# A change to a kernel

A Trainium2 kernel in raw Bass. Each change is traced through the code before it is run; then its result is given, and at the end why.

## The inputs

From the reference program:

~~~python
kernel_name = 'mk_gnn_preln_d4_gnn_r8_1b7988'
~~~

The reference program's inputs, by name, type and shape:

~~~text
x: float32 [6250, 128]
src: int32 [106250]
dst: int32 [106250]
edge_attr_128: float32 [106250, 128]
L0_gnn_W: float32 [128, 128]
L0_gnn_a: float32 [256]
L1_gnn_W1_w: float32 [128, 128]
L1_gnn_W1_b: float32 [128]
L1_gnn_W2_w: float32 [128, 128]
L1_gnn_W2_b: float32 [128]
L1_gnn_Watt_w: float32 [128, 128]
L1_gnn_Watt_b: float32 [128]
L1_gnn_a: float32 [256, 1]
L2_gnn_W_pre: float32 [128, 128]
L2_gnn_b_pre: float32 [128]
L2_gnn_W_conv: float32 [3, 128, 128]
L2_gnn_b_conv: float32 [3, 128]
L2_gnn_W_upd: float32 [3, 256, 128]
L2_gnn_b_upd: float32 [3, 128]
L3_gnn_W_f: float32 [384, 128]
L3_gnn_b_f: float32 [128]
L3_gnn_W_s: float32 [384, 128]
L3_gnn_b_s: float32 [128]
~~~

## The kernel

This version passes the check below. Parts that the changes do not touch are left out, as marked.

~~~python
from contextlib import ExitStack
import concourse.bass as bass
from concourse import mybir
F32 = mybir.dt.float32
BF16 = mybir.dt.bfloat16
I32 = mybir.dt.int32
ALU = mybir.AluOpType
ACT = mybir.ActivationFunctionType
AX = mybir.AxisListType
RMAX = bass.bass_isa.ReduceOp.max
P = 128
N = 6250
E = 106250
D = 128
BLKS = -(-N // P)
# ... lines 16 to 43 left out
SPAN = 4
GRPS = -(-BLKS // SPAN)
NEAR = (0, 1, -1)
# ... lines 47 to 52 left out
LATE = 4 * BLKS
# ... lines 54 to 59 left out
SLAB = NB * 131 + 36
# ... lines 61 to 79 left out
class BlockWords:
    def __init__(self, nc, eng, table, lag):
        self.nc, self.eng, self.table, self.lag = nc, eng, table, lag
    def words(self, s, n):
        return self.nc.values_load_multi_w_load_instructions(
            self.table[0:1, bass.ds(s - self.lag, n)], engines=[self.eng.engine], min_val=0, max_val=0x3F3F3F3F,
            skip_runtime_bounds_check_because="a word holds four numbers below 64")[1]
# ... lines 87 to 94 left out
def hold_wait(eng, passed):
    eng.sem_inc(passed, 1)
def gnn(nc, io, out):
    with ExitStack() as ctx:
        def sb(name, shape, dt=F32):
            return ctx.enter_context(nc.sbuf_tensor(name, shape, dt))
# ... lines 101 to 114 left out
        slab_b = sb("slab_b", [P, SLAB])
# ... lines 116 to 125 left out
        lane_bf = sb("lane_bf", [P, P], BF16)
# ... lines 127 to 132 left out
        spare = [sb(f"spare{n}", [P, U * P]) for n in range(3)]
        tri = spare[1][:, P:2 * P]
        late = sb("late", [P, GRPS * LATE + 4 * GRPS * len(NEAR)])
# ... lines 136 to 138 left out
        by_dst = {"count": BATCHES, "idx": sb("dst_idx", [P, TILES], I32), "lo": sb("dst_lo", [P, TILES]),
                  "words": sb("dst_words", [1, BATCHES], I32), "same": sb("dst_same", [P, TILES]),
                  "noloop": late[:, 0:TILES], "edge": sb("dst_edge", [P, TILES], I32)}
# ... lines 142 to 146 left out
        adjacency = dram("adjacency", [GRPS * ITEMS // KEEP, P, KEEP * SPAN * P], BF16)
# ... lines 148 to 159 left out
        def constants():
            made = sem("c_made")
            with nc.Block() as block:
                @block.gpsimd
                def _(pool):
# ... lines 165 to 168 left out
                    pool.iota(lane_bf[:], pattern=[[1, P]], base=0, channel_multiplier=0,
# ... lines 170 to 184 left out
        def sort_views(home):
            work = slab_b
# ... lines 187 to 201 left out
        pick = spare[2][:, 0:P]
# ... lines 203 to 210 left out
        def lanes_of(sp, lanes, edges, loaded):
            for a, b in ((0, 112), (112, P - 1)):
                sp.dma_start(lanes[a:b, :], edges[a * COLS:b * COLS].rearrange("(p c) -> p c", c=COLS)
                             ).then_inc(loaded, 16)
            sp.dma_start(lanes[P - 1:P, 0:LASTROW], edges[(P - 1) * COLS:E].rearrange("(p c) -> p c", p=1)
# ... lines 216 to 226 left out
        def sort_sources(chunks):
            v = sort_views(slab_a)
            dst_i, src_i, dst_blk = v["key"], v["nbr"], v["blk"]
            col = lambda n: slab_b[:, n * COLS:(n + 1) * COLS]
# ... lines 231 to 255 left out
            with ExitStack() as local, nc.Block() as block:
# ... lines 257 to 303 left out
                def _(dve):
                    count = [0]
                    def link(ins):
                        count[0] += 1
                        ins.then_inc(chain, 1)
                        dve.wait_ge(chain, count[0])
# ... lines 310 to 330 left out
                    for b in range(HALF):
# ... lines 332 to 334 left out
                        dve.tensor_scalar(spot, src_blk, float(b), 0.0, ALU.is_equal, ALU.add,
# ... lines 336 to 361 left out
                    blocks_in = slice(0, BLKS)
# ... lines 363 to 380 left out
                    for c in range(CHUNKS0):
                        n = min(2 * CHUNK0, GROUPS - c * 2 * CHUNK0)
                        js = slice(c * 2 * CHUNK0, c * 2 * CHUNK0 + n)
                        h = hit[:, 0:n * BUCKETS].rearrange("p (j b) -> p j b", b=BUCKETS)
                        over = lambda a: a[:, 0:BUCKETS].unsqueeze(1).to_broadcast([P, n, BUCKETS])
                        link(dve.tensor_tensor(h, group_no[:, js].unsqueeze(2).to_broadcast([P, n, BUCKETS]),
# ... lines 387 to 396 left out
                        dve.sem_inc(placed, 1)
# ... lines 398 to 404 left out
                    link(dve.tensor_tensor(by_src["same"][:, 1:TILES0], tb[:, 1:TILES0], tb[:, 0:TILES0 - 1],
                                           ALU.is_equal))
# ... lines 407 to 413 left out
                def _(pe):
# ... lines 415 to 423 left out
                    pe.matmul(bas[:, 0:BLKS], number[0:BLKS, 1:2].to_broadcast([BLKS, P]),
# ... lines 425 to 450 left out
        def place_edges(tag, key_in, nbr_in, home, order, with_loops, pool_program=None):
# ... lines 452 to 462 left out
            with ExitStack() as local, nc.Block() as block:
# ... lines 464 to 483 left out
                def _(dve):
                    def body(dve):
                        count = [0]
                        def link(ins):
                            count[0] += 1
                            ins.then_inc(chain, 1)
                            dve.wait_ge(chain, count[0])
                        rec = v["record"]
                        def find_windows():
# ... lines 493 to 499 left out
                            dve.sem_inc(counted, 1)
# ... lines 501 to 521 left out
                            dve.sem_inc(counted, 1)
# ... lines 523 to 529 left out
                            for n, near in enumerate(NEAR):
                                link(dve.scalar_tensor_tensor(start_of, apart, -float(near), begun, ALU.is_equal, ALU.mult))
# ... lines 532 to 537 left out
                            link(dve.scalar_tensor_tensor(in_order[:, :], tot[:, 5:6], 0.0, fits[:, :],
                                                          ALU.is_equal, ALU.mult))
                        def low_numbers():
                            link(dve.tensor_single_scalar(v["int2"], v["key"], P - 1, ALU.bitwise_and))
                            link(dve.tensor_scalar(v["scan"], v["blk"], float(BLKS), -1000.0, ALU.is_equal, ALU.mult))
# ... lines 543 to 567 left out
                        def count_step(s, r):
                            if past(s, 2):
                                dve.wait_ge(masked, s - 1)
                            dve.tensor_scalar(v[("mask", "pos")[r]], v["blk"], lane[:, bass.ds(s, 1)], 0.0,
                                              ALU.is_equal, ALU.add, accum_out=cnt[:, bass.ds(s, 1)]).then_inc(masked, 1)
# ... lines 573 to 578 left out
                        if with_loops:
                            link(dve.scalar_tensor_tensor(fits[:, :], tot[:, 3:4], 0.0, fits[:, :],
                                                          ALU.is_equal, ALU.mult))
# ... lines 582 to 593 left out
                        if with_loops:
# ... lines 595 to 597 left out
                            link(dve.tensor_scalar(number(6), part[0:BUCKETS, :], float(BLKS - 1), float(2 * ROWS),
                                                   ALU.is_equal, ALU.mult))
# ... lines 600 to 628 left out
                        link(dve.tensor_tensor(order["same"][:, 1:TILES], tb[:, 1:TILES], tb[:, 0:TILES - 1],
                                               ALU.is_equal))
# ... lines 631 to 644 left out
                        def place_pair(i):
                            done = i * 6 + counts
                            pair = [(i * 2 + u, v[("mask", "mask2")[u]], v[("scan", "scan2")[u]]) for u in range(2)]
                            for u, (b, mask, scan) in enumerate(pair):
                                if past(i, 1):
                                    dve.wait_ge(masked, done - 1 + u)
                                dve.tensor_scalar(mask, v["blk"], lane[:, bass.ds(b, 1)], None, ALU.is_equal
# ... lines 652 to 672 left out
                        with dve.If(is_in_order(dve) == 0):
                            low_numbers()
                            link(dve.tensor_tensor(v["mask"], v["key"], v["nbr"], ALU.is_equal))
# ... lines 676 to 685 left out
                def _(pe):
                    def body(pe):
# ... lines 688 to 698 left out
                        if with_loops:
# ... lines 700 to 703 left out
                            weight_of = bucket[0:BUCKETS, 6:7].to_broadcast([BUCKETS, P])
# ... lines 705 to 709 left out
                        pe.matmul(bas[:, 0:BUCKETS], start[0:BUCKETS, 2:3].to_broadcast([BUCKETS, P]),
# ... lines 711 to 718 left out
                        if with_loops:
                            pe.wait_ge(counted, 6)
                            pe.matmul(bas[:, 128:128 + BUCKETS], bucket[0:BUCKETS, 2:3].to_broadcast([BUCKETS, P]),
# ... lines 722 to 763 left out
        scatter_rec = spare[0][:, 0:SR * SU * REC].rearrange("p (s n) -> p s n", s=SR)
        scatter_slot = spare[1][:, 0:SR * SU].bitcast(I32).rearrange("p (s n) -> p s n", s=SR)
# ... lines 766 to 813 left out
        def load_orders():
            got, rowed, widened, turned, named = (sem(f"ls_{n}") for n in ("got", "rowed", "widened", "turned", "named"))
            raw = slab_b[:, 0:TILES * REC]
            words = raw.rearrange("p (t w) -> p t w", w=REC)
            packs = -(-TILES0 // P)
            packed, loose = slab_b[:, 0:packs * P].bitcast(I32), slab_b[:, packs * P:2 * packs * P]
            whole, low = (slab_b[:, n * packs * P:n * packs * P + TILES0].bitcast(I32) for n in (2, 3))
# ... lines 821 to 825 left out
            with ExitStack() as local, nc.Block() as block:
# ... lines 827 to 860 left out
                def _(dve):
                    with dve.If(is_in_order(dve) == 1):
# ... lines 863 to 881 left out
                        dve.tensor_tensor(loop, ends[0][:, 0:TILES], nbr, ALU.is_equal).then_inc(named, 1)
# ... lines 883 to 898 left out
        def load_weights(pool_program=None):
            got, multiplied = sem("w_got"), sem("w_multiplied")
            w0 = slab_b[:, 0:128]
            w1t = slab_b[:, 128:256]
            a01 = slab_b[:, 256:260]
            cols = slab_b[:, 260:264]
            wct = slab_b[:, 512:896].rearrange("p (n f) -> p n f", f=D)
            top = slab_b[:, 896:1280].rearrange("p (n f) -> p n f", f=D)
            filled = sem("w_filled")
            with ExitStack() as local, nc.Block() as block:
# ... lines 909 to 914 left out
                for n in range(3):
                    loads += [(wct[:, n, :], io["wconv_t"][n]), (top[:, n, :], io["wupd"][n, 0:D, :]),
                              (weights[f"own{n}"][:, :], io["wupd"][n, D:2 * D, :]),
                              (biases[f"u{n}"][:, :], io["bupd"][n:n + 1, :].to_broadcast([P, D]))]
# ... lines 919 to 921 left out
                loads += [(biases["l1"][:, 0:D], io["b1"].to_broadcast([P, D])),
                          (biases["l1w2"][:, :], io["b2"].to_broadcast([P, D])),
                          (biases["pre"][:, :], io["bpre"].to_broadcast([P, D])),
                          (biases["td"][:, 0:D], io["bf"].to_broadcast([P, D])),
                          (biases["td"][:, D:2 * D], io["bs"].to_broadcast([P, D]))]
# ... lines 927 to 931 left out
                def _(pe):
# ... lines 933 to 935 left out
                    pe.matmul(ps[1][:, 2:4], cols[:, 0:1].to_broadcast([P, P]), a01[:, 2:4], start=True, stop=True)
                    for n in range(3):
                        pe.matmul(ps[2 + n][:, 0:D], wct[:, n, :], top[:, n, :], start=True, stop=True)
                        last = pe.matmul(ps[2 + n][:, D:2 * D], cols[:, 1 + n:2 + n].to_broadcast([P, P]),
# ... lines 940 to 957 left out
        def norm(tag, pool_program=None):
            chain, rooted = sem(f"{tag}_chain"), sem(f"{tag}_rooted")
            sq = blocks(slab_b)
            mean, var, std, inv = (stats[:, i, :] for i in range(4))
            wide = lambda a: a.unsqueeze(2).to_broadcast([P, a.shape[1], D])
            halves = (slice(0, NB // 2), slice(NB // 2, NB))
# ... lines 964 to 969 left out
                    def link(ins):
                        count[0] += 1
                        ins.then_inc(chain, 1)
                        dve.wait_ge(chain, count[0])
# ... lines 974 to 991 left out
        def dense(tag, sources, mats, bias, width, target=None, target2=None, table=None, relu=False,
# ... lines 993 to 1003 left out
            with ExitStack() as local, nc.Block() as block:
# ... lines 1005 to 1050 left out
                def _(dve):
                    def body(dve):
                        def step(q, r):
# ... lines 1054 to 1059 left out
                            for dst, at, w in halves:
                                if bias is None:
                                    last = dve.tensor_copy(dst, op[r][:, :, at:at + w])
                                else:
                                    last = dve.tensor_tensor(dst, op[r][:, :, at:at + w],
                                                             bias[:, at:at + w].unsqueeze(1).to_broadcast([P, DB, w]),
# ... lines 1066 to 1070 left out
                            if own_column is not None:
                                last = dve.tensor_tensor(own[:, bass.ds(q * DB, DB)], op[r][:, :, own_column],
                                                         bias[:, own_column:own_column + 1].to_broadcast([P, DB]),
# ... lines 1074 to 1129 left out
                        for k in range(U):
                            pool.indirect_dma_start(
                                out=place[:, r, k, :], out_offset=None, in_=table,
                                in_offset=bass.IndirectOffsetOnAxis(
                                    ap=stage_idx[:, half * ARING + r, k:k + 1], axis=0)
                            ).then_inc(got[r], 16)
            pairs_of_turns = order["count"] // (ARING * TURNS)
            fetch(0, 0)
            turns(0, True, False)
            with pool.Fori(1, pairs_of_turns - 1) as i:
                turns(i * TURNS, False, False)
            turns((pairs_of_turns - 1) * TURNS, False, True)
        def arrived(eng, got, s, r, per):
            ring = len(got)
            eng.wait_ge(got[r], (s // ring + 1) * per if isinstance(s, int) else (s - r) // ring * per + per)
        class Windows:
            def __init__(self):
                self.got, self.chain, self.ready, self.turned, self.taken = (
                    sem(f"wn_{n}") for n in ("got", "chain", "ready", "turned", "taken"))
                self.raw = slab_a[:, 0:WINDOWS * P].bitcast(I32)
                self.src, self.dst, self.part_i = (slab_a[:, (WINDOWS + 8 * n) * P:(WINDOWS + 8 * n + 8) * P] for n in range(3))
                self.pieces = [(c, min(8, WINDOWS - c)) for c in range(0, WINDOWS, 8)]
            def load(self, pool):
                rows_of = grouped
                for c in range(WINDOWS):
                    pool.indirect_dma_start(
                        out=self.raw[:, c * P:(c + 1) * P], out_offset=None, in_=rows_of,
                        in_offset=bass.IndirectOffsetOnAxis(ap=win_idx[:, c:c + 1], axis=0)).then_inc(self.got, 16)
            def groups(self, c, n):
                return [g for g in range(GRPS) if c <= 2 * g < min(c + n, 25)]
            def on_vector(self, dve, banks):
                count = [0]
                taken = [0]
                def link(ins):
                    count[0] += 1
                    ins.then_inc(self.chain, 1)
                    dve.wait_ge(self.chain, count[0])
                def take(out, turned):
                    taken[0] += 1
# ... lines 1169 to 1174 stand in the diff
                        src, dst = self.src[:, 0:width * P], self.dst[:, 0:width * P]
                        part_i = self.part_i[:, 0:width * P].bitcast(I32)
                        if n:
                            dve.wait_ge(self.turned, taken[0])
                        link(dve.tensor_scalar(part_i, w, 21, 63, ALU.logical_shift_right, ALU.bitwise_and))
                        link(dve.tensor_scalar(src, part_i, float(P), None, ALU.mult))
                        link(dve.tensor_single_scalar(part_i, w, 255, ALU.bitwise_and))
                        link(dve.tensor_tensor(src, part_i, src, ALU.add))
                        link(dve.tensor_scalar(part_i, w, 8, 8191, ALU.logical_shift_right, ALU.bitwise_and))
                        link(dve.tensor_tensor(dst, part_i, src, ALU.is_equal))
                        link(dve.scalar_tensor_tensor(dst, dst, 1000.0, part_i, ALU.mult, ALU.add))
                        columns = lambda a: a.rearrange("p (c w) -> p c w", w=P)
                        link(dve.tensor_tensor(columns(dst), columns(dst), win_base[:, c:c + width].unsqueeze(2)
                                               .to_broadcast([P, width, P]), ALU.subtract))
                        link(dve.tensor_scalar(src, src, win_base[:, 28:29], None, ALU.subtract))
                        dve.sem_inc(self.ready, 1)
                        for g in self.groups(c, width):
                            bank = banks[g % 2][:].rearrange("p k e -> p (k e)").rearrange("p (e s) -> p e s", s=64)
                            out = pair_numbers(g).rearrange("p i e -> p e i")
                            if g < GRPS - 1:
# ... lines 1195 to 1202 stand in the diff
                        for h in range(2):
                            turned = banks[n % 2][:].rearrange("p k e -> p (k e)")[:, h * P:(h + 1) * P]
                            dve.tensor_copy(near_numbers(0)[:, n, 4 * h + first:4 * h + SPAN],
                                            turned[:, first + near:SPAN + near])
                            dve.tensor_copy(near_numbers(slice(1, GRPS - 1))[:, :, n, 4 * h:4 * h + SPAN],
                                            turned[:, SPAN + near:BLKS - 1 + near].rearrange("p (g j) -> p g j", j=SPAN))
                            last = dve.tensor_copy(near_numbers(GRPS - 1)[:, n, 4 * h:4 * h + 1],
                                                   turned[:, BLKS - 1 + near:BLKS + near])
                        last.then_inc(self.taken, 1)
            def on_tensor(self, pe, banks):
                with pe.If(is_in_order(pe) == 1):
                    count = 0
                    for n, (c, width) in enumerate(self.pieces):
                        pe.wait_ge(self.ready, n + 1)
                        for g in self.groups(c, width):
                            bank = banks[g % 2][:].rearrange("p k e -> p (k e)")
                            if g > 1:
                                pe.wait_ge(self.taken, g - 1)
                            for h, numbers in enumerate((self.src, self.dst)):
                                for u in range(2 if g < GRPS - 1 else 1):
                                    at = 2 * g + u - c
                                    last = pe.transpose(bank[:, (2 * h + u) * P:(2 * h + u + 1) * P],
                                                        numbers[:, at * P:(at + 1) * P], ident[:])
                            last.then_inc(self.turned, 1)
                    pe.wait_ge(self.taken, GRPS)
                    for n in range(len(NEAR)):
                        if n >= 2:
                            pe.wait_ge(self.taken, GRPS + n)
                        for h, numbers in enumerate((self.src, self.dst)):
                            at = 25 + n - self.pieces[-1][0]
                            last = pe.transpose(banks[n % 2][:].rearrange("p k e -> p (k e)")[:, h * P:(h + 1) * P],
                                                numbers[:, at * P:(at + 1) * P], ident[:])
                        last.then_inc(self.turned, 1)
        late_bf = late[:, :].bitcast(BF16)
        def pair_numbers(g):
            return late_bf[:, g * 2 * LATE:(g + 1) * 2 * LATE].rearrange("p (i e) -> p i e", e=8)
        def near_numbers(g):
            return late_bf[:, GRPS * 2 * LATE:].rearrange("p (g n e) -> p g n e", n=len(NEAR), e=8)[:, g]
        def attention(tag, table, order, own, sums, floor_at_zero, maxima=None, prelude=None):
            mask_ready, scored, leaky = sem(f"{tag}_mask"), sem(f"{tag}_scored"), sem(f"{tag}_leaky")
            positive, passed = sem(f"{tag}_positive"), sem(f"{tag}_dve_passed")
            shift, chain, probs = sem(f"{tag}_shift"), sem(f"{tag}_chain"), sem(f"{tag}_probs")
            turned, copied, mixed = sem(f"{tag}_turned"), sem(f"{tag}_copied"), sem(f"{tag}_mixed")
            merged, cleared = sem(f"{tag}_merged"), sem(f"{tag}_cleared")
            ring = rings[:, 0:ARING * U * W_ATT].rearrange("p (r k f) -> p r k f", r=ARING, k=U)
            at = [0]
            def work(n):
                at[0] += n
                return slab_b[:, at[0] - n:at[0]]
            tiles4 = lambda a: a.rearrange("p (k e) -> p k e", k=U)
            mask = [tiles4(work(U * P // 2).bitcast(BF16)) for _ in range(2)]
            score = [tiles4(work(U * P)) for _ in range(2)]
            prob = [tiles4(work(U * P)) for _ in range(2)]
            prob_t = [tiles4(work(U * P)) for _ in range(2)]
            top = [work(U) for _ in range(2)]
            run = [work(U + 1) for _ in range(5)]
            drop = [work(U) for _ in range(2)]
            minus = [work(U) for _ in range(2)]
            decay = [work(U) for _ in range(5)]
            op0 = ALU.mult if floor_at_zero else ALU.add
            lanes_bf = lane_bf[:].unsqueeze(1).to_broadcast([P, U, P])
            K = 4
            count = order["count"]
            with ExitStack() as local, nc.Block() as block:
                xp = [local.enter_context(nc.psum_tensor(f"{tag}_x{r}", [P, U, P], F32)) for r in range(2)]
                tp = local.enter_context(nc.psum_tensor(f"{tag}_t", [P, U, P], F32))
                op = [local.enter_context(nc.psum_tensor(f"{tag}_o{r}", [P, U, 256], F32)) for r in range(2)]
                got = [sem(f"{tag}_got{r}") for r in range(ARING)]
                @block.gpsimd
# ... lines 1272 to 1274 left out
                def _(dve):
# ... lines 1276 to 1283 left out
                    def step(s, rr, word):
                        r = rr % 2
                        block_of = load.blocks(word) if past(s, 4) else None
                        if within(s, count):
                            lo = order["lo"][:, bass.ds(s * U, U)].unsqueeze(2).to_broadcast([P, U, P])
# ... lines 1289 to 1311 left out
                        def link(ins, n):
                            ins.then_inc(chain, 1)
                            return q * K + n
# ... lines 1315 to 1339 left out
                def _(pe):
# ... lines 1341 to 1343 left out
                    def step(s, rr, word):
                        r = rr % 2
                        if within(s, count):
# ... lines 1347 to 1351 left out
                            for k in range(U):
                                pe.matmul(xp[r][:, k, :], mask[r][:, k, :], far_bf[:], start=True, stop=False)
                                pe.matmul(xp[r][:, k, :], ring[:, rr, k, D + 1:D + 2].to_broadcast([P, P]),
                                          quarter[:], start=False, stop=False)
                                last = pe.matmul(xp[r][:, k, :], quarter[:],
                                                 own[:, bass.ds(block_of[k], 1)].to_broadcast([P, P]),
# ... lines 1358 to 1406 left out
        def spread(tag, table, sums, when=None):
            hot_ready, mixed, merged, cleared = (sem(f"{tag}_{n}") for n in ("hot", "mixed", "merged", "cleared"))
            wide = ARING * U * D
            ring = rings[:, 0:wide].rearrange("p (r k f) -> p r k f", r=ARING, k=U)
            hot = [rings[:, wide + r * U * P:wide + (r + 1) * U * P].rearrange("p (k e) -> p k e", k=U)
                   for r in range(2)]
            with ExitStack() as local, nc.Block() as block:
# ... lines 1414 to 1420 left out
                @block.vector
                def _(dve):
                    def body(dve):
                        dve.memset(sums, 0.0).then_inc(cleared, 1)
                        dve.wait_ge(cleared, 1)
                        load = BlockWords(nc, dve, by_dst["words"], 2)
                        def step(s, rr, word):
                            r = rr % 2
                            if past(s, 2):
                                dve.wait_ge(mixed, s - 1)
                            block_of = load.blocks(word) if past(s, 2) else None
                            for k in range(U):
                                if within(s, BATCHES):
                                    last = dve.tensor_scalar(hot[r][:, k, :], lane[:],
                                                             by_dst["noloop"][:, bass.ds(s * U + k, 1)], None,
                                                             ALU.is_equal)
                                    if k == U - 1:
                                        last.then_inc(hot_ready, 1)
                                if past(s, 2):
                                    q = s - 2
                                    acc = sums[:, bass.ds(block_of[k], 1), :].rearrange("p b f -> p (b f)")
                                    dve.wait_ge(merged, q * U + k)
                                    dve.tensor_tensor(acc, acc, op[r][:, k, :], ALU.add).then_inc(merged, 1)
                        steps(dve, BATCHES, ARING, 2, step, load)
                    only(when, dve, body)
                @block.tensor
                def _(pe):
                    def body(pe):
                        def step(s, rr):
                            r = rr % 2
                            pe.wait_ge(hot_ready, s + 1)
                            arrived(pe, got, s, rr, 16 * U)
                            if past(s, 2):
                                pe.wait_ge(merged, (s - 1) * U)
                            for k in range(U):
                                last = pe.matmul(op[r][:, k, :], hot[r][:, k, :], ring[:, rr, k, :], start=True, stop=True)
                            last.then_inc(mixed, 1)
                        steps(pe, BATCHES, ARING, 0, step)
                    only(when, pe, body)
# ... lines 1460 to 1466 stand in the diff
        def ordered_only(eng, body):
            with eng.If(is_in_order(eng) == 1):
                body(eng)
        def first_state():
            turned, copied, made, biased, back = (sem(f"st_{n}") for n in ("turned", "copied", "made", "biased", "back"))
            high, left, middle, low = (sem(f"st_{n}") for n in ("high", "left", "middle", "low"))
            columns, named = sem("st_columns"), sem("st_named")
            hi, mid, lo = terms(0)
            h_t = [rings[:, r * 512:(r + 1) * 512] for r in range(2)]
            span = lambda g: slice(g * SPAN * P, g * SPAN * P + narrow(g))
            with ExitStack() as local, nc.Block() as block:
                hp, up, tp = ([local.enter_context(nc.psum_tensor(f"st_{n}{r}", [P, SPAN * P], F32)) for r in range(2)]
                              for n in "hut")
                @block.tensor
                def _(pe):
                    def body(pe):
                        for n, name in enumerate(("pre", "u0", "u1", "u2")):
                            last = pe.transpose(hp[0][:, n * P:(n + 1) * P], biases[name][:, :], ident[:])
                        last.then_inc(columns, 1)
                        pe.wait_ge(named, 1)
                        for s in range(GRPS + 2):
                            if s < GRPS:
                                if s >= 2:
                                    pe.wait_ge(copied, s - 1)
                                for u in range(narrow(s) // P):
                                    last = pe.transpose(hp[s % 2][:, u * P:(u + 1) * P], h_v[:, s * SPAN + u, :], ident[:])
                                last.then_inc(turned, 1)
                            if 1 <= s < GRPS + 1:
                                q = s - 1
                                pe.wait_ge(copied, q + 1)
                                if q >= 2:
                                    pe.wait_ge(biased, q - 1)
                                pe.matmul(up[q % 2][:, 0:narrow(q)], weights["pre"][:, :], h_t[q % 2][:, 0:narrow(q)],
                                          start=True, stop=True).then_inc(made, 1)
                            if s >= 2:
                                q = s - 2
                                pe.wait_ge(biased, q + 1)
                                if q >= 2:
                                    pe.wait_ge(left, q - 1)
                                for u in range(narrow(q) // P):
                                    b = q * SPAN + u
                                    last = pe.transpose(tp[q % 2][:, u * P:(u + 1) * P], state_t[:, b * P:(b + 1) * P],
                                                        ident[:])
                                last.then_inc(back, 1)
                    ordered_only(pe, body)
                @block.scalar
                def _(act):
                    def body(act):
                        for s in range(GRPS + 3):
                            if s < GRPS:
                                act.wait_ge(turned, s + 1)
                                if s >= 2:
                                    act.wait_ge(made, s - 1)
                                act.activation(h_t[s % 2][:, 0:narrow(s)], hp[s % 2][:, 0:narrow(s)], ACT.Copy
                                               ).then_inc(copied, 1)
                            if 1 <= s < GRPS + 1:
                                q = s - 1
                                act.wait_ge(made, q + 1)
                                act.activation(state_t[:, span(q)], up[q % 2][:, 0:narrow(q)], ACT.Identity,
                                               bias=bias_col[:, 0:1]).then_inc(biased, 1)
                            if 2 <= s < GRPS + 2:
                                q = s - 2
                                act.wait_ge(back, q + 1)
                                act.activation(hi[:, span(q)], tp[q % 2][:, 0:narrow(q)], ACT.Copy).then_inc(high, 1)
                            if s >= 3:
                                q = s - 3
                                act.wait_ge(left, q + 1)
                                act.activation(mid[:, span(q)], remainder[:, 0:narrow(q)], ACT.Copy).then_inc(middle, 1)
                    ordered_only(act, body)
                @block.vector
                def _(dve):
                    def body(dve):
# ... lines 1539 to 1545 stand in the diff
                                dve.wait_ge(low, q)
                            dve.tensor_tensor(remainder[:, 0:narrow(q)], tp[q % 2][:, 0:narrow(q)], hi[:, span(q)],
                                              ALU.subtract).then_inc(left, 1)
                            dve.wait_ge(middle, q + 1)
                            dve.tensor_tensor(lo[:, span(q)], remainder[:, 0:narrow(q)], mid[:, span(q)], ALU.subtract
                                              ).then_inc(low, 1)
                    ordered_only(dve, body)
        def block_sums():
            hot_ready, built, counted, summed = (sem(f"bs_{n}") for n in ("hot", "built", "counted", "summed"))
            taken, updated, relued, back = (sem(f"bs_{n}") for n in ("taken", "updated", "relued", "back"))
            high, left, middle, low = (sem(f"bs_{n}") for n in ("high", "left", "middle", "low"))
            stored, loaded = ([sem(f"bs_{n}{r}") for r in range(AHEAD)] for n in ("stored", "loaded"))
            once = GRPS * ITEMS
# ... lines 1559 to 1565 stand in the diff
                return g - 1 if beyond == 0 and 1 <= g <= PASSES * GRPS else None
            with ExitStack() as local, nc.Block() as block:
                cp, ap = ([local.enter_context(nc.psum_tensor(f"bs_{n}{r}", [P, SPAN * P], F32)) for r in range(2)]
                          for n in "ca")
                up, tp = (local.enter_context(nc.psum_tensor(f"bs_{n}", [P, SPAN * P], F32)) for n in "ut")
                @block.vector
                def _(dve):
                    def body(dve):
                        for t in range(PASSES * once + 30):
                            if t < once:
                                g, i = divmod(t, ITEMS)
# ... lines 1577 to 1589 stand in the diff
                                w = narrow(g)
                                if n == PASSES - 1:
                                    dve.wait_ge(back, q + 1)
                                    mine = x_v[:, g * SPAN:g * SPAN + w // P, :].rearrange("p b f -> p (b f)")
                                    dve.tensor_tensor(mine, mine, tp[:, 0:w], ALU.add).then_inc(left, 1)
                                else:
                                    dve.wait_ge(high, q + 1)
                                    if q:
                                        dve.wait_ge(low, q)
                                    dve.tensor_tensor(remainder[:, 0:w], tp[:, 0:w], terms((n + 1) % 2)[0][:, span(g)],
                                                      ALU.subtract).then_inc(left, 1)
                            q = ended(t, 20)
                            if q is not None and q < (PASSES - 1) * GRPS:
                                n, g = divmod(q, GRPS)
                                w = narrow(g)
                                dve.wait_ge(middle, q + 1)
                                dve.tensor_tensor(terms((n + 1) % 2)[2][:, span(g)], remainder[:, 0:w],
                                                  terms((n + 1) % 2)[1][:, span(g)], ALU.subtract).then_inc(low, 1)
                    ordered_only(dve, body)
                @block.tensor
                def _(pe):
                    def body(pe):
                        def add_up(t):
                            q, i = divmod(t, ITEMS)
                            n, g = divmod(q, GRPS)
                            w = narrow(g)
                            if n == 0:
                                pe.wait_ge(counted, t + 1)
                            else:
                                chunk = t // KEEP - chunks
                                pe.wait_ge(loaded[chunk % AHEAD], 16 * (chunk // AHEAD + 1))
                                if g == 0 and i < BLKS and i % SPAN == 0:
                                    pe.wait_ge(low, (n - 1) * GRPS + i // SPAN + 1)
                            if i == 0 and q >= 2:
                                pe.wait_ge(taken, q - 1)
                            counts = kept[:, t % (AHEAD * KEEP), :]
                            for k, part in enumerate(terms(n % 2)):
                                if i < BLKS:
                                    last = pe.matmul(ap[q % 2][:, 0:w], part[:, i * P:(i + 1) * P], counts[:, 0:w],
                                                     start=(i == 0 and k == 0), stop=False)
                                for u in range(w // P if i >= BLKS else 0):
                                    b = min(max(0, g * SPAN + u + NEAR[i - BLKS]), BLKS - 1)
                                    last = pe.matmul(ap[q % 2][:, u * P:(u + 1) * P], part[:, b * P:(b + 1) * P],
                                                     counts[:, u * P:(u + 1) * P], start=False,
                                                     stop=(i == ITEMS - 1 and k == 2 and u == w // P - 1))
                            last.then_inc(summed, 1)
                        for t in range(PASSES * once + 30):
                            if t < once:
                                g = t // ITEMS
                                pe.wait_ge(hot_ready, t + 1)
# ... lines 1640 to 1647 stand in the diff
                            q = ended(t, 7)
                            if q is not None:
                                n, g = divmod(q, GRPS)
                                w = narrow(g)
                                pe.wait_ge(taken, q + 1)
                                if q:
                                    pe.wait_ge(relued, q)
                                pe.matmul(up[:, 0:w], weights[f"agg{n}"][:, :], agg_s[:, 0:w], start=True, stop=False)
                                pe.matmul(up[:, 0:w], weights[f"own{n}"][:, :], state_t[:, span(g)], start=False, stop=True
                                          ).then_inc(updated, 1)
                            q = ended(t, 11)
                            if q is not None:
                                n, g = divmod(q, GRPS)
                                pe.wait_ge(relued, q + 1)
                                if q:
                                    pe.wait_ge(left, q)
                                for u in range(narrow(g) // P):
                                    b = g * SPAN + u
                                    last = pe.transpose(tp[:, u * P:(u + 1) * P], state_t[:, b * P:(b + 1) * P], ident[:])
                                last.then_inc(back, 1)
                    ordered_only(pe, body)
                @block.scalar
                def _(act):
                    def body(act):
                        for t in range(PASSES * once + 30):
                            if t < once:
                                g = t // ITEMS
                                act.wait_ge(built, t + 1)
                                if t >= AHEAD * KEEP:
                                    before = t // KEEP - AHEAD
                                    act.wait_ge(summed, t - AHEAD * KEEP + 1)
                                    act.wait_ge(stored[before % AHEAD], 16 * (before // AHEAD + 1))
                                act.activation(kept[:, t % (AHEAD * KEEP), 0:narrow(g)], cp[t % 2][:, 0:narrow(g)], ACT.Copy
                                               ).then_inc(counted, 1)
                            q = ended(t, 4)
                            if q is not None:
                                w = narrow(q % GRPS)
                                act.wait_ge(summed, (q + 1) * ITEMS)
                                if q:
                                    act.wait_ge(updated, q)
                                act.activation(agg_s[:, 0:w], ap[q % 2][:, 0:w], ACT.Copy).then_inc(taken, 1)
                            q = ended(t, 9)
                            if q is not None:
                                n, g = divmod(q, GRPS)
# ... lines 1692 to 1695 left out
                            if q is not None and q < (PASSES - 1) * GRPS:
                                n, g = divmod(q, GRPS)
# ... lines 1698 to 1701 left out
                            if q is not None and q < (PASSES - 1) * GRPS:
                                n, g = divmod(q, GRPS)
# ... lines 1704 to 1723 left out
        def gated(tag, table, edge_rows, own_gate, own_core, sums):
            hot_ready, turned, copied, joined = (sem(f"{tag}_{n}") for n in ("hot", "turned", "copied", "joined"))
# ... lines 1726 to 1731 left out
            lanes = lambda a: a[:].unsqueeze(1).to_broadcast([P, U, P])
# ... lines 1733 to 1739 left out
            hot = [tiles4(a[:, 0:512]) for a in spare + [by_dst["noloop"]]]
# ... lines 1741 to 1746 left out
            with ExitStack() as local, nc.Block() as block:
# ... lines 1748 to 1775 left out
                def _(dve):
# ... lines 1777 to 1779 left out
                    def numbers(s):
                        return by_dst["lo"][:, bass.ds(s * U, U)].unsqueeze(2).to_broadcast([P, U, P])
                    def step(s, r4, word):
# ... lines 1783 to 1805 left out
                        if within(s, BATCHES):
                            if past(s, 2):
                                dve.wait_ge(copied, s - 1)
                            dve.tensor_tensor(hot_bf[r], lanes(lane_bf), numbers(s), ALU.is_equal
                                              ).then_inc(hot_ready, 1)
# ... lines 1811 to 1816 left out
                def _(pe):
                    load = BlockWords(nc, pe, by_dst["words"], 1)
                    def step(s, r4, word):
                        r = r4 % 2
                        if within(s, BATCHES):
                            pe.wait_ge(hot_ready, s + 1)
# ... lines 1823 to 1845 left out
                        if past(s, 3):
# ... lines 1847 to 1850 left out
                            for k in range(U):
                                last = pe.matmul(op[c][:, k, :], hot[(r4 - 3) % RING][:, k, :], core[c][:, k, :],
# ... lines 1853 to 1856 left out
                def _(act):
                    act.preload_act_table_set("natural_log_exp_and_others")
                    def step(s, r4):
                        r = r4 % 2
                        if within(s, BATCHES):
                            act.wait_ge(hot_ready, s + 1)
                            if past(s, RING):
                                act.wait_ge(mixed, s - (RING - 1))
                            act.activation(hot[r4], hot_bf[r], ACT.Copy)
# ... lines 1866 to 1892 left out
                        def link(ins):
                            count[0] += 1
                            ins.then_inc(chain, 1)
                            dve.wait_ge(chain, count[0])
# ... lines 1897 to 1908 left out
        spread_out = lambda a: a.unsqueeze(2).to_broadcast([P, BLKS, D])
# ... lines 1910 to 1924 left out
        def finish0(dve, link):
            link(dve.tensor_scalar(node[:, 0, :], weight, 0.0, None, ALU.is_equal))
# ... lines 1927 to 1971 left out
        prod_w = blocks(slab_b)
# ... lines 1973 to 1994 left out
        own_gate, own_core = blocks(slab_a), blocks(slab_b)
# ... lines 1996 to 2039 left out
~~~

## The check

Each version is built for the chip and then run in the instruction-level simulator with its race detector on. The run must end, and the outputs must be finite and agree with the reference within bounds. A version can fail by a data race, a semaphore race, a deadlock, NaN or inf, wrong values, a read of memory that it has not written, or a refusal by the build. The simulator fills memory that was never written with NaN and refuses most reads of bytes that still belong to an earlier tile. The race detector takes semaphore waits and drains, with what follows from them, as order. Queue order serves between TensorE's matmuls and transposes, except in the row-tile case below; on another engine it does not order a compute instruction's write after an earlier compute instruction's read, whatever the distance. It also counts as data races, when nothing orders them, two engines on one PSUM bank and 32-partition quadrant, reads included; two matmuls from different row tiles of one tiling mode into one bank and quadrant; and two Pool instructions in which different Q7 cores both read or both write the same 16 partitions, the cores being counted from each operand's start partition. A wait on an engine's compute instruction covers its earlier compute instructions. Most reads of SBUF or PSUM bytes last written under another tensor's name are refused, padding included.

## Change 1, to the kernel above

~~~diff
--- before.py
+++ after.py
@@ -1169,6 +1169,7 @@
                     dve.wait_ge(self.turned, taken[0])
                     dve.tensor_copy(out, turned).then_inc(self.taken, 1)
                 with dve.If(is_in_order(dve) == 1):
+                    link(dve.memset(late[:, (GRPS - 1) * LATE:], -1.0))
                     dve.wait_ge(self.got, 16 * WINDOWS)
                     for n, (c, width) in enumerate(self.pieces):
                         w = self.raw[:, c * P:(c + width) * P]
@@ -1195,8 +1196,7 @@
                                 take(out, bank[:, :, 0:BLKS])
                             else:
                                 take(out[:, 0:8:4, :], bank[:, 0:8:4, 0:BLKS])
-                    dve.memset(near_numbers(slice(0, GRPS)), -1.0).then_inc(self.taken, 1)
-                    dve.wait_ge(self.taken, taken[0] + 1)
+                    dve.sem_inc(self.taken, 1)
                     for n, near in enumerate(NEAR):
                         dve.wait_ge(self.turned, GRPS + n + 1)
                         first = max(0, -near)
@@ -1460,7 +1460,7 @@
         narrow = lambda g: P if g == GRPS - 1 else SPAN * P
         state_t, agg_s = slab_acc[:, 0:BLKS * P], slab_acc[:, BLKS * P:BLKS * P + SPAN * P]
         remainder = slab_a[:, BLKS * P:BLKS * P + SPAN * P]
-        lane8 = slab_b[:, BLKS * P:BLKS * P + SPAN * P].bitcast(BF16).rearrange("p (l e) -> p l e", e=8)
+        lane2 = slab_b[:, BLKS * P:BLKS * P + P].bitcast(BF16).rearrange("p (l e) -> p l e", e=2)
         def terms(parity):
             half = BLKS * P // 2
             return [slab[:, parity * half:(parity + 1) * half].bitcast(BF16) for slab in (slab_h, slab_a, slab_b)]
@@ -1539,7 +1539,7 @@
                         dve.wait_ge(columns, 1)
                         dve.tensor_copy(bias_col[:, :], hp[0][:].rearrange("p (n f) -> p n f", f=P)[:, :, 0]
                                         ).then_inc(named, 1)
-                        dve.tensor_copy(lane8, lane_bf[:].unsqueeze(2).to_broadcast([P, P, 8]))
+                        dve.tensor_copy(lane2, lane_bf[:].unsqueeze(2).to_broadcast([P, P, 2]))
                         for q in range(GRPS):
                             dve.wait_ge(high, q + 1)
                             if q:
@@ -1559,7 +1559,8 @@
             chunks = once // KEEP
             LAG = 2
             span = lambda g: slice(g * SPAN * P, g * SPAN * P + narrow(g))
-            hot = [a[:, :].bitcast(BF16).rearrange("p (l e) -> p l e", e=8) for a in spare]
+            hot = [a[:, :].bitcast(BF16).rearrange("p (x l e) -> p x l e", x=4, e=2) for a in spare]
+            lanes = lane2.unsqueeze(1).to_broadcast([P, 4, P, 2])
             kept = rings[:, 0:AHEAD * KEEP * SPAN * P // 2].bitcast(BF16).rearrange("p (r f) -> p r f", f=SPAN * P)
             def ended(t, after):
                 g, beyond = divmod(t - after, ITEMS)
@@ -1577,13 +1578,9 @@
                                 if t >= 3:
                                     dve.wait_ge(built, t - 2)
                                 numbers = pair_numbers(g)[:, i, :] if i < BLKS else near_numbers(g)[:, i - BLKS, :]
-                                if g < GRPS - 1:
-                                    dve.tensor_tensor(hot[t % 3], lane8, numbers.unsqueeze(1).to_broadcast([P, P, 8]),
-                                                      ALU.is_equal).then_inc(hot_ready, 1)
-                                else:
-                                    dve.tensor_tensor(hot[t % 3][:, :, 0:8:4], lane8[:, :, 0:8:4],
-                                                      numbers[:, 0:8:4].unsqueeze(1).to_broadcast([P, P, 2]),
-                                                      ALU.is_equal).then_inc(hot_ready, 1)
+                                numbers = numbers.rearrange("p (x e) -> p x e", e=2).unsqueeze(2)
+                                dve.tensor_tensor(hot[t % 3], lanes, numbers.to_broadcast([P, 4, P, 2]),
+                                                  ALU.is_equal).then_inc(hot_ready, 1)
                             q = ended(t, 16)
                             if q is not None:
                                 n, g = divmod(q, GRPS)
@@ -1640,8 +1637,8 @@
                                 if t >= 2:
                                     pe.wait_ge(counted, t - 1)
                                 for u in range(narrow(g) // P):
-                                    last = pe.matmul(cp[t % 2][:, u * P:(u + 1) * P], hot[t % 3][:, :, u],
-                                                     hot[t % 3][:, :, SPAN + u], start=True, stop=True)
+                                    last = pe.matmul(cp[t % 2][:, u * P:(u + 1) * P], hot[t % 3][:, u // 2, :, u % 2],
+                                                     hot[t % 3][:, 2 + u // 2, :, u % 2], start=True, stop=True)
                                 last.then_inc(built, 1)
                             if LAG <= t < PASSES * once + LAG:
                                 add_up(t - LAG)
~~~

### Trace

1. The hunks, in order.
 - Hunk 1 adds `link(dve.memset(late[:, (GRPS - 1) * LATE:], -1.0))` at the start of the in-order branch of `on_vector`. It touches SBUF `late` and semaphore `chain`.
 - Hunk 2 removes the memset of `near_numbers(slice(0, GRPS))` with its increment and its wait on `taken`, and puts `dve.sem_inc(self.taken, 1)` there.
 - Hunk 3 replaces `lane8` by `lane2`, with P words at `slab_b[:, BLKS * P:]`.
 - Hunk 4 fills `lane2`.
 - Hunk 5 views `hot` as `(x l e)` with x=4, e=2, and adds `lanes`.
 - Hunk 6 makes one compare for all groups, the last included.
 - Hunk 7 re-indexes the operands of the `cp` matmuls.

2. Sizes. N = 6250 gives BLKS = 49. SPAN = 4 gives GRPS = 13. LATE = 4 * 49 = 196 fp32 words, which is 392 bf16 = 49 items of 8. `late` has 13 * 196 + 4 * 13 * 3 = 2548 + 156 = 2704 words. The new memset covers words 2352 to 2703. In bf16 numbers these are 4704 to 5407, exactly `pair_numbers(12)` (4704 to 5095) and all `near_numbers` (from 5096). The range is in bounds and covers what it is meant to cover.

3. Does the memset collide with `by_dst["noloop"]`, which is `late[:, 0:TILES]`? E = 106250 entries are about 831 tiles of 128 before padding, far below word 2352, though the exact TILES line is left out. Within `on_vector`, later writers of the range are the take for g = 12 and the near copies. `link` increments `chain` and waits for it, so the memset has finished before any of them.

4. What bytes does the memset leave? `late = sb("late", [P, GRPS * LATE + ...])` takes the default `dt=F32`. The memset writes the fp32 value -1.0, which is 0xBF800000. The readers go through `late_bf = late[:, :].bitcast(BF16)`. Of each word, the low half is bf16 element 2k and the high half is element 2k+1. So every even bf16 element holds 0x0000 = 0.0 and every odd one holds 0xBF80 = -1.0. The removed memset went through `near_numbers`, a bf16 view, and left -1.0 in every element. The question is whether any even element is read before a copy overwrites it.

5. Near copies, per n. For near = 0 and near = 1, `first = max(0, -near)` is 0, so group 0 gets e = 4h to 4h+3, all eight. Groups 1 to 11 get all eight from the rearranged copy. Group 12 gets e = 0 and e = 4, the only ones used since `narrow(12)` is P and u is 0. For near = -1 (n = 2), `first` is 1, and group 0 is written at `4 * h + first:4 * h + SPAN`, that is e = 1..3 and 5..7. Elements e = 0 and e = 4 of group 0, item n = 2, keep the memset's value. Their bf16 offsets are 5096 + 16 + 0 = 5112 and 5116, both even. They hold 0.0 in all 128 partitions.

6. The effect in `block_sums`. At t = 51 - 0 * ITEMS, item i = BLKS + 2 of group 0, `numbers` is `near_numbers(0)[:, 2, :]`. The compare is `is_equal` against `lanes`, copies of `lane_bf`, an iota with base 0 and step 1. With number 0.0, lane 0 matches in every partition, in both e = 0 and e = 4. A -1.0 matches no lane. Then `cp[:, 0:P]` for u = 0 is the product of two one-hot arrays, each with column 0 equal to one on 128 partitions. Entry [0, 0] becomes 128 where it was 0.

7. Is that count used? In `add_up`, for i = BLKS + 2, g = 0, u = 0: `b = min(max(0, 0 + 0 + NEAR[2]), BLKS - 1)` = max(0, -1) = 0. The matmul multiplies `part[:, 0:P]` by `counts[:, 0:P]`, which adds 128 times the state of node 0 to node 0's own sum, for each of the terms. No mask stands between `cp`, the Copy into `kept` and this matmul. `kept` goes on to later passes through the stored chunks, so the error repeats and spreads to node 0's receivers. It is finite.

8. Other leftovers of the fp32 memset. `pair_numbers(12)` keeps it at e = 1, 2, 3, 5, 6, 7, since the take writes `out[:, 0:8:4, :]`. The compare now reads these, finite values, and the matmul for group 12 runs only u = 0, reading e = 0 and e = 4. Those 0.0 values at e = 2 and 6 are harmless there.

9. `dve.sem_inc(self.taken, 1)`: can it fire before the take of g = 12 ends? That take does `tensor_copy(out, turned).then_inc(self.taken, 1)` with no wait after it. The Trainium skill's PSUM page warns that an increment by the sequencer alone is not a completion signal for earlier engine work. PE waits `pe.wait_ge(self.taken, GRPS)`, 13, then transposes n = 0 into `banks[0]`, which g = 12 (12 % 2 = 0) also used. Twelve takes plus an early increment make 13. The removed wait on `taken[0] + 1` used to hold the engine, and the removed increment hung on an engine instruction queued after the copy. Against this, the check says that a wait on an engine's compute instruction covers its earlier compute ones, and whether `sem_inc` counts as one is not shown. This stays a possible race, of data or of increments, not a certain one.

10. Views. `hot` has U * P = 512 words if U is 4, which is 1024 bf16 = 4 * 128 * 2. Number e goes to x = e // 2, place e % 2. For u = 3: `hot[:, 1, :, 1]` is e = 3, and `hot[:, 3, :, 1]` is e = 7 = SPAN + 3. The indices match the old ones. `lane2` is 128 words = 256 bf16, filled before the loops of `block_sums`, inside the old `lane8` range. The compare has three free dims and reads only SBUF on VectorE. Nothing fails here.

11. The value of `is_in_order` on the drawn inputs is not printed. All the changed code stands behind that branch, so the faults act if it is taken.

12. Forecast: the fp32 fill leaves bf16 zeros at two read positions and puts a count of 128 in the matrix on every schedule. The early `sem_inc` is a possible race that would be met sooner, but it rests on how the increment is taken. Wrong, finite values are the expected failure.

Verdict before the run: it gives wrong values (chance of passing: 7 in 100).

### Result

The version failed with a semaphore race.

~~~text
SemaphoreRace: PE (I-11411) waits for semaphore $107 wn_taken >= 13, which can be met by DVE (I-9357) (incremented it to 13) and also by DVE (I-9358) (incremented it to 14): on hardware the wait may pass after either.
~~~

## Trying a fix

Step 9: DVE I-9358 is likely the bare `dve.sem_inc(self.taken, 1)`, which nothing orders after I-9357, likely group 12's take; PE's wait for 13 can pass early. Steps 4 to 7 found a second fault, the fp32 fill, mended too through `late_bf`.

~~~diff
--- before.py
+++ after.py
@@ -1170,5 +1170,5 @@
                     dve.tensor_copy(out, turned).then_inc(self.taken, 1)
                 with dve.If(is_in_order(dve) == 1):
-                    link(dve.memset(late[:, (GRPS - 1) * LATE:], -1.0))
+                    link(dve.memset(late_bf[:, (GRPS - 1) * 2 * LATE:], -1.0))
                     dve.wait_ge(self.got, 16 * WINDOWS)
                     for n, (c, width) in enumerate(self.pieces):
@@ -1197,5 +1197,4 @@
                             else:
                                 take(out[:, 0:8:4, :], bank[:, 0:8:4, 0:BLKS])
-                    dve.sem_inc(self.taken, 1)
                     for n, near in enumerate(NEAR):
                         dve.wait_ge(self.turned, GRPS + n + 1)
@@ -1228,5 +1227,5 @@
                     for n in range(len(NEAR)):
                         if n >= 2:
-                            pe.wait_ge(self.taken, GRPS + n)
+                            pe.wait_ge(self.taken, GRPS + n - 1)
                         for h, numbers in enumerate((self.src, self.dst)):
                             at = 25 + n - self.pieces[-1][0]
~~~

The 13 takes now make 13 alone. The first near copies make 14, but only after PE has passed its wait and posted their transposes. PE's last wait, now for 14, counts those copies before `banks[0]` is reused. The bf16 fill puts -1.0 at offsets 5112 and 5116. The risk is a left-out reader of `taken` or of the old contents of `late`; both look unlikely. Chance of passing: 87 in 100.

The patched version passed the check.

The run confirms that the patched version passes in the simulator; it was not run on a chip. The patch cures the race: only copies now increment `taken`. It gives up the change's `sem_inc` and adds no wait. A `dve.wait_ge(self.taken, taken[0])` before the `sem_inc`, with PE's threshold left alone, was another way to order the two increments; it was not run. The `late_bf` hunk was not run alone, so it is not proven. The instructions' identities were marked likely; the counts in the message bear them out, since the printed lines make 13 takes and the bare `sem_inc` is the next increment, to 14.

## Why change 1 failed

By the PSUM page of the Trainium skill, a semaphore operation is a sequencer instruction: it waits for earlier instructions to be dispatched, not completed. Before the change, the increment hung on the near memset, a VectorE instruction behind the copy. A chip would be harmed too: PE could transpose into `banks[0]` while the copy still reads it, a bank collision or overwritten data. The second fault's rule: a fill must leave the intended value in every element as its readers view it; an fp32 -1.0 read as bf16 does not.

The trace in hindsight. Step 9 found the pair and the arithmetic, then stopped: "whether `sem_inc` counts as one is not shown". The PSUM page it cited names sem ops as sequencer instructions, so the sentence about an engine's compute instruction covering earlier ones could not apply. The printed `ready` increment shows the contrast: `link` waits for the `tensor_scalar` that precedes `dve.sem_inc(self.ready, 1)`.

Step 12 granted that the race would be met sooner, yet forecast wrong values because it held the race for merely possible. A checker that asks which increments can meet a wait needs no unlucky timing to report it.

The arithmetic of steps 4 to 7 recounts correctly. That fault was not run on its own. The patched version does not have it, because it fills through `late_bf` from `(GRPS - 1) * 2 * LATE`, bf16 4704.

To carry over. When a change moves a semaphore increment from an engine instruction to a bare `sem_inc`, check whether an unwaited earlier instruction increments the same semaphore and whether any wait's threshold can be met by either of the two. Check too whether a waiter takes the bare increment as the completion of an earlier, unwaited instruction, whatever semaphore that instruction increments.
